# A change to a kernel

A Trainium2 kernel in raw Bass. Each change is traced through the code before it is run; then its result is given, and at the end why.

## The inputs

The reference program's inputs, by name, type and shape:

~~~text
x: float32 [4096, 512]
adj: int32 [4096, 4096]
L0_gnn_W: float32 [8, 512, 64]
L0_gnn_a1: float32 [8, 64]
L0_gnn_a2: float32 [8, 64]
L1_gnn_W: float32 [512, 512]
L1_gnn_a: float32 [1, 8, 128]
L2_gnn_W: float32 [512, 512]
L2_gnn_a_l: float32 [4, 128]
L2_gnn_a_r: float32 [4, 128]
L3_gnn_w_self: float32 [512, 512]
L3_gnn_w_neigh: float32 [512, 512]
~~~

## The kernel

This version passes the check below. Parts that the changes do not touch are left out, as marked.

~~~python
import concourse.bass as bass
from concourse import mybir
from contextlib import ExitStack
F32 = mybir.dt.float32
BF16 = mybir.dt.bfloat16
F16 = mybir.dt.float16
I32 = mybir.dt.int32
ALU = mybir.AluOpType
ACT = mybir.ActivationFunctionType
AX = mybir.AxisListType
N = 4096
F = 512
P = 128
NC = N // P
KC = F // P
EPS = 1e-5
SLOPE = 0.2
VSCALE = 512.0
ONE = 1
# ... lines 20 to 29 left out
        self.H = heads
        self.D = F // heads
# ... lines 32 to 38 left out
def load_adjacency(nc, adj, mask, mask_dram, ident_bf):
    ctx = ExitStack()
    with ctx:
        raw = [ctx.enter_context(nc.sbuf_tensor(f"adj_raw{b}", [P, N], I32)) for b in range(2)]
        one = [ctx.enter_context(nc.sbuf_tensor(f"adj_one{b}", [P, N], BF16)) for b in range(2)]
        G = 4
        odd = [ctx.enter_context(nc.sbuf_tensor(f"adj_odd{b}", [P, NC // 2, G * P], BF16)) for b in range(2)]
        turned = [[ctx.enter_context(nc.psum_tensor(f"adj_turned{b}{g}", [P, 8, P], BF16)) for g in range(4)]
                  for b in range(2)]
        sems = []
        def sem(name):
            sems.append(nc.alloc_semaphore(name))
            return sems[-1]
# ... lines 52 to 61 left out
        def _(sp):
            with sp.Fori(0, NC // 2) as t:
                for b in range(2):
                    sp.wait_ge(converted[b], ONE + t)
                    sp.dma_start(raw[b][:, :], adj[bass.ds((2 * t + b) * P, P), :]).then_inc(loaded[b], 16)
        @block.vector
        def _(dve):
            with dve.Fori(0, NC // 2) as t:
                for b in range(2):
# ... lines 71 to 74 left out
                    for g in range(2):
                        dve.wait_ge(bank_turned[b], ONE + 4 * t + g + 1)
                        nc.vector.tensor_copy(mask[:, 8 * g:8 * g + 8, bass.ds((2 * t + b) * P, P)],
                                              turned[b][g][:, :, :]).then_inc(kept[b], 1)
        @block.scalar
        def _(act):
            with act.Fori(0, NC // (2 * G)) as t:
                for s in range(2):
                    act.wait_ge(stored[s], ONE + 16 * t)
                    for c in range(G):
                        b = c % 2
                        for g in range(2, 4):
                            act.wait_ge(bank_turned[b], ONE + 4 * (4 * t + 2 * s + c // 2) + g + 1)
                            nc.scalar.activation(odd[s][:, 8 * (g - 2):8 * (g - 2) + 8, c * P:(c + 1) * P],
                                                 turned[b][g][:, :, :], ACT.Copy).then_inc(staged[b], 1)
# ... lines 90 to 92 left out
            for s in range(2):
                act.wait_ge(stored[s], ONE + 16 * (NC // (2 * G)))
        @block.tensor
        def _(pe):
            with pe.Fori(0, NC // 2) as t:
                for b in range(2):
# ... lines 99 to 101 left out
                    for g in range(4):
                        for c in range(8):
                            j = (2 * (8 * (g % 2) + c) + g // 2) * P
                            last = nc.tensor.transpose(turned[b][g][:, c, :], one[b][:, j:j + P], ident_bf[:, :])
                        last.then_inc(bank_turned[b], 1)
    free_semaphores(nc, sems)
class Norm:
    def __init__(self, nc, sb, sem, G):
        self.nc, self.G = nc, G
# ... lines 111 to 118 left out
        self.step = sem("norm_step")
        self.STEPS = G + 10
        self.ve_ready, self.ln_done, self.rs0_ready = sem("ve_ready"), sem("ln_done"), sem("rs0_ready")
        self.ready = sem("x_ready")
    def rows(self, dve, g, x, b):
        nc, G, step, base = self.nc, self.G, self.step, ONE + self.STEPS * g
        st, mt = self.stats, self.mt
        for c in range(G):
            nc.vector.bn_stats(st[:, c, :], x[:, b, c, :]).then_inc(step, 1)
        dve.wait_ge(self.ready, ONE + G * g)
        dve.wait_ge(step, base + G)
        nc.vector.tensor_tensor(mt[:, 0, :], st[:, :, 1], st[:, :, 4], ALU.subtract).then_inc(step, 1)
        nc.vector.tensor_tensor(mt[:, 1, :], st[:, :, 1], st[:, :, 4], ALU.add).then_inc(step, 1)
        nc.vector.tensor_tensor(mt[:, 2, :], st[:, :, 2], st[:, :, 5], ALU.add).then_inc(step, 1)
        dve.wait_ge(step, base + G + 3)
        nc.vector.tensor_tensor(mt[:, 3, :], mt[:, 0, :], mt[:, 0, :], ALU.mult).then_inc(step, 1)
        nc.vector.tensor_scalar(mt[:, 4, :], mt[:, 2, :], 1.0 / F, EPS, ALU.mult, ALU.add).then_inc(step, 1)
        nc.vector.tensor_scalar(self.mean[:, :], mt[:, 1, :], 0.5, None, ALU.mult).then_inc(step, 1)
        dve.wait_ge(step, base + G + 6)
        nc.vector.scalar_tensor_tensor(self.ve[:, :], mt[:, 3, :], 0.25, mt[:, 4, :], ALU.mult, ALU.add).then_inc(self.ve_ready, 1)
        dve.wait_ge(self.rs0_ready, ONE + g + 1)
        nc.vector.tensor_tensor(self.rt[:, 0, :], self.rs0[:, :], self.rs0[:, :], ALU.mult).then_inc(step, 1)
        dve.wait_ge(step, base + G + 6 + 1)
        nc.vector.tensor_tensor(self.rt[:, 1, :], self.rt[:, 0, :], self.ve[:, :], ALU.mult).then_inc(step, 1)
        dve.wait_ge(step, base + G + 6 + 2)
        nc.vector.tensor_scalar(self.rt[:, 2, :], self.rt[:, 1, :], -0.5, 1.5, ALU.mult, ALU.add).then_inc(step, 1)
        dve.wait_ge(step, base + G + 6 + 3)
        nc.vector.tensor_tensor(self.rs[:, :], self.rt[:, 2, :], self.rs0[:, :], ALU.mult).then_inc(step, 1)
        dve.wait_ge(step, base + G + 6 + 4)
        for c in range(G):
            nc.vector.tensor_scalar(x[:, b, c, :], x[:, b, c, :], self.mean[:, c:c + 1], self.rs[:, c:c + 1],
                                    ALU.subtract, ALU.mult).then_inc(self.ready, 1)
    def rsqrt(self, act, g):
        act.wait_ge(self.ve_ready, ONE + g + 1)
        self.nc.scalar.activation(self.lnv[:, :], self.ve[:, :], ACT.Ln).then_inc(self.ln_done, 1)
        act.wait_ge(self.ln_done, ONE + g + 1)
        self.nc.scalar.activation(self.rs0[:, :], self.lnv[:, :], ACT.Exp, scale=-0.5).then_inc(self.rs0_ready, 1)
def add_elu(nc, dve, g, xg, og, neg, sems):
    dve.wait_ge(sems["added"], ONE + 2 * g)
    nc.vector.tensor_scalar(neg[:, :, :], og, 0.0, None, ALU.min).then_inc(sems["neg"], 1)
    nc.vector.scalar_tensor_tensor(xg, og, 0.0, xg, ALU.max, ALU.add).then_inc(sems["added"], 1)
    dve.wait_ge(sems["exp"], ONE + g + 1)
    dve.wait_ge(sems["added"], ONE + 2 * g + 1)
    nc.vector.scalar_tensor_tensor(xg, neg[:, :, :], -1.0, xg, ALU.add, ALU.add).then_inc(sems["added"], 1)
def prepare(nc, lay, number, x_in, attn, elu, w, a_src, a_dst, x_out, v_dram, f1_dram, cols, ident):
    H, D = lay.H, lay.D
    f12, beta, ndelta, rowf = cols
    G = 4
    NG = NC // G
    ln = attn is not None
    LOADS = 16 * (2 if ln else 1)
    ctx = ExitStack()
    with ctx:
        def sb(name, shape, dt):
            return ctx.enter_context(nc.sbuf_tensor(f"{name}_{number}", shape, dt))
        def ps(name, shape, dt):
            return ctx.enter_context(nc.psum_tensor(f"{name}_{number}", shape, dt))
        sems = []
        def sem(name):
            sems.append(nc.alloc_semaphore(f"{name}_{number}"))
# ... lines 179 to 185 stand in the diff
            o = sb("o", [P, 2, G, F], F32)
            neg = wa_tmp
# ... lines 188 to 218 stand in the diff
        block = ctx.enter_context(nc.Block())
# ... lines 220 to 229 stand in the diff
                    .then_inc(w_loaded, 16)
# ... lines 231 to 244 stand in the diff
            dve.wait_ge(a_loaded, ONE + 32)
            for k in range(2):
                nc.vector.tensor_tensor(wa_tmp[:, :, :], w_sb[:, :, :],
                                        a_bc[:, k:k + 1, :].to_broadcast([P, KC, F]), ALU.mult).then_inc(wa_step, 1)
                dve.wait_ge(wa_step, ONE + 2 * k + 1)
                nc.vector.tensor_reduce(wa[:, :, k * H:(k + 1) * H],
# ... lines 251 to 257 stand in the diff
                    add_elu(nc, dve, g, xg, og, neg, eluw)
                else:
# ... lines 260 to 267 stand in the diff
                nc.vector.tensor_copy(beta[:, bass.ds(G * g, G), :, 0:H], ebr[:, :, :, :]).then_inc(rho_step, 1)
                dve.wait_ge(rho_step, ONE + 4 * g + 3)
# ... lines 270 to 309 stand in the diff
            dve.wait_ge(rf_step, ONE + 4)
# ... lines 311 to 386 stand in the diff
                    elif c == 0:
                        pe.wait_ge(x_loaded[b], ONE + LOADS * r + LOADS)
                    if c < 2:
                        pe.wait_ge(xT_ready, ONE + G * g)
                    else:
                        pe.wait_ge(xT_ready, ONE + G * g + c - 1)
# ... lines 393 to 420 stand in the diff
    f12, beta, ndelta, rowf = cols
    D1 = D + 1
    NB = CB // CPB
    BLOCKS = H * NIB
    U = 4
    ROUNDS = NC // U
    ctx = ExitStack()
    with ctx:
        def sb(name, shape, dt):
            return ctx.enter_context(nc.sbuf_tensor(f"{name}_{number}", shape, dt))
        sems = []
        def sem(name):
            sems.append(nc.alloc_semaphore(f"{name}_{number}"))
            return sems[-1]
        val = sb("val", [P, NC, VW], F16)
        f1b = [sb(f"f1b{b}", [P, 1, IB], F32) for b in range(2)]
        odd = [sb(f"odd{k}", [P, IB], BF16) for k in range(U // 2)]
        y = [sb(f"y{u}", [P, IB], BF16) for u in range(U)]
        S = [sb(f"S{b}", [P, IB], BF16) for b in range(2)]
        T = [sb(f"T{b}", [P, IB], BF16) for b in range(2)]
        part = sb("part", [P, 2, NB, CPB, D1], F32)
        res = part[:, 1, :, :, :].rearrange("p n q d -> p (n q d)")[:, 0:CB * D]
        rden = sb("rden", [P, NB, CPB], F32)
        acc = ctx.enter_context(nc.psum_tensor(f"acc_{number}", [P, NB, 512], F32))
# ... lines 445 to 455 left out
        v_v = v_dram[:, 0:H * VW].rearrange("(q c p) m -> q p c m", c=U, p=P)
        out_v = attn.rearrange("(b c p) f -> b p c f", c=CB, p=P)
        @block.sync
        def _(sp):
            def f1_load(h, ib, b):
                sp.dma_start(f1b[b][:, :, :], f1_dram[bass.ds(h, 1), ib * IB:(ib + 1) * IB].partition_broadcast(P))\
                    .then_inc(f1_loaded[b], 16)
            def v_load(h, q):
                sp.dma_start(val[:, bass.ds(q * U, U), :], v_v[q][:, :, bass.ds(h * VW, VW)])\
                    .then_inc(v_last_loaded if isinstance(q, int) and q == ROUNDS - 1 else v_loaded, 16)
            def odd_loads(m, ib, jq):
                for k in range(U // 2):
                    sp.wait_ge(z_ready[2 * k + 1], ONE + m * ROUNDS + jq)
                    sp.dma_start(odd[k][:, :], mask_dram[2 * jq + k][:, ib * IB:(ib + 1) * IB])\
                        .then_inc(odd_loaded[k], 16)
            def next_values(h, m, q):
                for u in range(U):
                    sp.wait_ge(st_used[u], ONE + m * ROUNDS + q + 1)
                v_load(h + 1, q)
            def store(h, ib, m):
                sp.wait_ge(res_ready, ONE + m + 1)
                sp.dma_start(out_v[ib][:, :, bass.ds(h * D, D)], res.rearrange("p (c d) -> p c d", c=CB)).then_inc(res_stored, 16)
            def head(h, first, last):
                for ib in range(NIB):
                    m = h * NIB + ib
                    odd_loads(m, ib, 1)
                    if not (first and ib == 0):
                        if ib == 0:
                            next_values(h - 1, m - 1, ROUNDS - 1)
                            store(h - 1, NIB - 1, m - 1)
                        else:
                            store(h, ib - 1, m - 1)
                        if not (last and ib == NIB - 1):
                            for u in range(U):
                                sp.wait_ge(y_ready[u], ONE + ROUNDS * m)
# ... lines 491 to 494 left out
                    with sp.Fori(2, ROUNDS) as jq:
                        odd_loads(m, ib, jq)
                        if ib == NIB - 1 and not last:
                            next_values(h, m, jq - 2)
                    if not (last and ib == NIB - 1):
# ... lines 500 to 508 left out
            with sp.Fori(1, H - 1) as h:
                head(h, False, False)
            head(H - 1, False, True)
            store(H - 1, NIB - 1, BLOCKS - 1)
            sp.wait_ge(res_stored, ONE + 16 * BLOCKS)
        @block.scalar
        def _(act):
            AHEAD = 2
            def sign(m, s, jq, u):
# ... lines 518 to 520 left out
                nc.scalar.activation(y[u][:, :], f1b[s][:, 0, :], ACT.Sign, bias=f12[:, U * jq + u, bass.ds(H + h, 1)])\
                    .then_inc(y_ready[u], 1)
            def t_part(m, jq):
# ... lines 524 to 526 left out
                nc.scalar.activation(T[u % 2][:, :], y[u][:, :], ACT.Relu, scale=ndelta[:, U * jq + u, bass.ds(h, 1)])\
                    .then_inc(t_ready[u], 1)
            def rounds(m, s, last):
# ... lines 530 to 614 left out
        def _(pe):
            def sums(m, jq):
                R = m * ROUNDS + jq
                for u in range(U):
                    for k, (M, ready) in enumerate(((S, s_ready), (T, t_ready))):
                        pe.wait_ge(ready[u], ONE + R + 1)
                        for c in range(CB):
                            at = (2 * (c % CPB) + k) * D1
                            for part_of in range(2):
                                v0 = (2 * k + part_of) * D1
                                last = nc.tensor.matmul(acc[:, c // CPB, at:at + D1], M[u % 2][:, c * P:(c + 1) * P],
# ... lines 626 to 639 left out
def last_layer(nc, x_in, attn, w_self, w_neigh, mask, mask_dram, y_dram, x_dram, out, ident, ident_bf):
    number = 3
    G = 4
    NG = NC // G
    ctx = ExitStack()
    with ctx:
        def sb(name, shape, dt):
            return ctx.enter_context(nc.sbuf_tensor(f"{name}_{number}", shape, dt))
# ... lines 648 to 653 left out
def self_product(nc, G, NG, x_in, attn, w_self, w_neigh, y_dram, x_dram, ident, r_bc, x0):
    ctx = ExitStack()
    with ctx:
        def sb(name, shape, dt):
            return ctx.enter_context(nc.sbuf_tensor(f"{name}_3a", shape, dt))
        def ps(name, shape, dt):
            return ctx.enter_context(nc.psum_tensor(f"{name}_3a", shape, dt))
        sems = []
        def sem(name):
            sems.append(nc.alloc_semaphore(f"{name}_3a"))
            return sems[-1]
# ... lines 665 to 670 left out
        neg = sb("neg", [P, G, F], F32)
        xT = sb("xT", [P, 2, KC, P], F32)
        ys = sb("ys", [P, 2, F], F32)
        norm = Norm(nc, sb, sem, G)
        eluw = {k: sem(f"elu_{k}") for k in ("neg", "exp", "added")}
        pT = [ps(f"pT{b}", [P, KC, P], F32) for b in range(2)]
        pW = [ps(f"pW{b}", [P, F], F32) for b in range(2)]
        w_loaded, rn_ready, rnb_ready, r_done, r_copied = (sem(n) for n in ("w_loaded", "rn_ready", "rnb_ready", "r_done", "r_copied"))
        w_turned, wT_ready = sem("w_turned"), sem("wT_ready")
        x_loaded = [sem(f"x_loaded{b}") for b in range(2)]
        x_stored = [sem(f"x_stored{b}") for b in range(2)]
        x0_ready = sem("x0_ready")
        turned = [sem(f"turned{b}") for b in range(2)]
        xT_ready, y_done, y_copied = sem("xT_ready"), sem("y_done"), sem("y_copied")
# ... lines 685 to 687 left out
        x_v = x_in.rearrange("(g c p) f -> g p c f", c=G, p=P)
        o_v = attn.rearrange("(g c p) f -> g p c f", c=G, p=P)
        xo_v = x_dram.rearrange("(g c p) f -> g p c f", c=G, p=P)
# ... lines 691 to 718 left out
        def _(act):
# ... lines 720 to 723 left out
            def products(g, r, b):
                act.wait_ge(x0_ready, ONE + g + 1)
                act.dma_start(xo_v[g], x[:, b, :, :]).then_inc(x_stored[b], 16)
                for c in range(G):
                    act.wait_ge(turned[b], ONE + G * r + c + 1)
                    act.wait_ge(y_done, ONE + G * g + c - 1 if c else ONE + G * g)
                    nc.scalar.activation(xT[:, c % 2, :, :], pT[c % 2][:, :, :], ACT.Copy).then_inc(xT_ready, 1)
                    act.wait_ge(y_done, ONE + G * g + c + 1)
                    act.wait_ge(y_stored[c % 2], ONE + 16 * (2 * g + c // 2))
                    nc.scalar.activation(ys[:, c % 2, :], pW[c % 2][:, :], ACT.Copy).then_inc(y_copied, 1)
                    act.wait_ge(y_copied, ONE + G * g + c + 1)
                    act.dma_start(y_v[G * g + c], ys[:, c % 2, :]).then_inc(y_stored[c % 2], 16)
# ... lines 736 to 753 left out
        def _(pe):
            pe.wait_ge(w_loaded, ONE + 32)
            for c in range(KC):
                if c >= 2:
                    pe.wait_ge(wT_ready, ONE + c - 1)
                for k in range(KC):
                    last = nc.tensor.transpose(pT[c % 2][:, k, :], w_rows[:, 0, k, c * P:(c + 1) * P], ident[:, :])
                last.then_inc(w_turned, 1)
            pe.wait_ge(rnb_ready, ONE + 1)
            for c in range(KC):
                last = nc.tensor.matmul(pW[0][:, c * P:(c + 1) * P], rn_b[:, c, :], ident[:, :], start=True, stop=True)
# ... lines 765 to 767 left out
            with pe.Fori(0, NG // 2) as r:
                for b in range(2):
                    g = 2 * r + b
                    for c in range(G):
# ... lines 772 to 776 left out
                        for kc in range(KC):
                            last = nc.tensor.transpose(pT[c % 2][:, kc, :], x[:, b, c, kc * P:(kc + 1) * P], ident[:, :])
# ... lines 779 to 784 left out
                        for kc in range(KC):
                            last = nc.tensor.matmul(pW[c % 2][:, :], xT[:, c % 2, kc, :], wT[:, kc, :],
# ... lines 787 to 789 left out
def neighbour_sums(nc, mask, mask_dram, ident_bf, x0, s_col):
    ctx = ExitStack()
    with ctx:
        def sb(name, shape, dt):
            return ctx.enter_context(nc.sbuf_tensor(f"{name}_3b", shape, dt))
        sems = []
        def sem(name):
            sems.append(nc.alloc_semaphore(f"{name}_3b"))
            return sems[-1]
# ... lines 799 to 801 left out
        acc = ctx.enter_context(nc.psum_tensor("acc_3b", [P, NC, 16], F32))
# ... lines 803 to 814 left out
        def _(dve):
# ... lines 816 to 821 left out
            nc.vector.tensor_tensor(rest[:, 1, :], rest[:, 0, :], parts[:, :, 1], ALU.subtract).then_inc(split, 1)
            dve.wait_ge(split, ONE + 4)
            nc.vector.tensor_copy(parts[:, :, 2], rest[:, 1, :]).then_inc(split, 1)
            for b in range(2):
                dve.wait_ge(used[b], ONE + NC // 4)
            nc.vector.tensor_reduce(s_col[:, :], acc[:, :, 0:3], AX.X, ALU.add).then_inc(summed, 1)
        @block.tensor
        def _(pe):
            def chunk(stationary, j):
                for c in range(NC):
                    last = nc.tensor.matmul(acc[:, c, 0:3], stationary[:, c * P:(c + 1) * P], parts[:, j, :],
                                            start=False, stop=False, skip_group_check=True)
                return last
            nc.tensor.matmul(acc[:, NC - 1, 14:16], ident_bf[:, :], ident_bf[:, 0:2], start=True, stop=True, skip_group_check=True)
            pe.wait_ge(split, ONE + 5)
            with pe.Fori(0, NC // 4) as t:
# ... lines 838 to 842 left out
def combine(nc, G, NG, y_dram, x_dram, r_bc, s_col, out):
    ctx = ExitStack()
    with ctx:
        def sb(name, shape, dt):
            return ctx.enter_context(nc.sbuf_tensor(f"{name}_3c", shape, dt))
        sems = []
        def sem(name):
            sems.append(nc.alloc_semaphore(f"{name}_3c"))
            return sems[-1]
        x = sb("x", [P, 2, G, F], F32)
        y = sb("y", [P, 2, G, F], F32)
        norm = Norm(nc, sb, sem, G)
# ... lines 855 to 859 left out
        x_v = x_dram.rearrange("(g c p) f -> g p c f", c=G, p=P)
# ... lines 861 to 863 left out
        def _(sp):
            with sp.Fori(0, NG // 2) as r:
                for b in range(2):
                    sp.wait_ge(stored[b], ONE + 16 * r)
                    sp.dma_start(x[:, b, :, :], x_v[2 * r + b]).then_inc(loaded[b], 16)
                    sp.dma_start(y[:, b, :, :], y_v[2 * r + b]).then_inc(loaded[b], 16)
        @block.scalar
        def _(act):
            with act.Fori(0, NG // 2) as r:
                for b in range(2):
                    g = 2 * r + b
                    norm.rsqrt(act, g)
                    act.wait_ge(norm.ready, ONE + G * g + G)
                    act.dma_start(out_v[g], x[:, b, :, :]).then_inc(stored[b], 16)
            for b in range(2):
                act.wait_ge(stored[b], ONE + 16 * (NG // 2))
        @block.vector
        def _(dve):
            with dve.Fori(0, NG // 2) as r:
                for b in range(2):
                    g = 2 * r + b
                    dve.wait_ge(loaded[b], ONE + 32 * r + 32)
                    for c in range(G):
                        nc.vector.scalar_tensor_tensor(y[:, b, c, :], r_bc[:, :], s_col[:, bass.ds(G * g + c, 1)],
                                                       y[:, b, c, :], ALU.mult, ALU.add).then_inc(y_step, 1)
# ... lines 889 to 892 left out
                    norm.rows(dve, g, x, b)
    free_semaphores(nc, sems)
def gat_kernel(nc, x, adj, W0, a1, a2, W1, a, W2, a_l, a_r, w_self, w_neigh, out):
    def dram(name, shape, dt):
        return nc.dram_tensor(name, shape, dt, kind="Internal").ap()
    f1_dram = dram("f1_rows", (8, N), F32)
    v_dram = dram("values", (N, 8 * 4 * 65), F16)
    attn = dram("attended", (N, F), F32)
    mask_dram = dram("mask_odd", (NC // 2, P, N), BF16)
    y_dram = dram("self_products", (N, F), F32)
    rows = [dram(f"rows{k}", (N, F), F32) for k in range(2)]
    ctx = ExitStack()
    with ctx:
        def sb(name, shape, dt):
            return ctx.enter_context(nc.sbuf_tensor(name, shape, dt))
        mask = sb("mask", [P, NC // 2, N], BF16)
        f12 = sb("f12", [P, NC, 16], F32)
        beta = sb("beta", [P, NC, 2, 8], BF16)
        rowf = sb("rowf", [P, NC, 16], F32)
        ndelta = sb("ndelta", [P, NC, 8], F32)
        ident = sb("ident", [P, P], F32)
        ident_bf = sb("ident_bf", [P, P], BF16)
        cols = (f12, beta, ndelta, rowf)
        made = ctx.enter_context(nc.semaphore("ident_made"))
        with nc.Block() as block:
            @block.gpsimd
            def _(pool):
                nc.gpsimd.memset(ident[:, :], 0.0).then_inc(made, 1)
                nc.gpsimd.memset(ident_bf[:, :], 0.0).then_inc(made, 1)
                pool.wait_ge(made, 2)
                for m in (ident, ident_bf):
                    nc.gpsimd.affine_select(out=m[:, :], in_=m[:, :], compare_op=ALU.not_equal, fill=1.0, base=0,
                                            pattern=[[-1, P]], channel_multiplier=1).then_inc(made, 1)
                pool.wait_ge(made, 4)
        eight, four = Layer(8), Layer(4)
        load_adjacency(nc, adj, mask, mask_dram, ident_bf)
        w0 = [W0[:, k * P:(k + 1) * P, :].rearrange("h k o -> k h o") for k in range(KC)]
        w1 = [W1[k * P:(k + 1) * P, :] for k in range(KC)]
        w2 = [W2[k * P:(k + 1) * P, :] for k in range(KC)]
        flat = [a1.rearrange("h o -> (h o)"), a2.rearrange("h o -> (h o)")]
        prepare(nc, eight, 0, x, None, False, w0, *flat, None, v_dram, f1_dram, cols, ident)
        attend(nc, eight, 0, mask, mask_dram, v_dram, f1_dram, attn, cols, ident_bf)
        flat = [a[0, :, k * 64:(k + 1) * 64] for k in range(2)]
        prepare(nc, eight, 1, x, attn, False, w1, *flat, rows[0], v_dram, f1_dram, cols, ident)
        attend(nc, eight, 1, mask, mask_dram, v_dram, f1_dram, attn, cols, ident_bf)
        flat = [m.rearrange("h o -> (h o)") for m in (a_l, a_r)]
        prepare(nc, four, 2, rows[0], attn, True, w2, *flat, rows[1], v_dram, f1_dram, cols, ident)
        attend(nc, four, 2, mask, mask_dram, v_dram, f1_dram, attn, cols, ident_bf)
        last_layer(nc, rows[1], attn, w_self, w_neigh, mask, mask_dram, y_dram, rows[0], out, ident, ident_bf)
_INS = ['x', 'adj', 'L0_gnn_W', 'L0_gnn_a1', 'L0_gnn_a2', 'L1_gnn_W', 'L1_gnn_a', 'L2_gnn_W', 'L2_gnn_a_l', 'L2_gnn_a_r',
        'L3_gnn_w_self', 'L3_gnn_w_neigh']
def kernel(**inputs):
    import numpy as np
# ... lines 946 to 952 stand in the diff
        arrays[f"in_{name}"] = a
        args.append(nc.dram_tensor(f"in_{name}", a.shape, mybir.dt.from_np(a.dtype), kind="ExternalInput").ap())
    args.append(nc.dram_tensor("out_0", (N, F), F32, kind="ExternalOutput").ap())
    gat_kernel(nc, *args)
    r = run_bass_kernel_spmd(nc, [arrays], core_ids=[0])
    return r.results[0]["out_0"]
~~~

## The check

Each version is built for the chip and then run in the instruction-level simulator with its race detector on. The run must end, and the outputs must be finite and agree with the reference within bounds. A version can fail by a data race, a semaphore race, a deadlock, NaN or inf, wrong values, a read of memory that it has not written, or a refusal by the build. The simulator fills memory that was never written with NaN and refuses most reads of bytes that still belong to an earlier tile. The race detector takes semaphore waits and drains, with what follows from them, as order. Queue order serves between TensorE's matmuls and transposes, except in the row-tile case below; on another engine it does not order a compute instruction's write after an earlier compute instruction's read, whatever the distance. It also counts as data races, when nothing orders them, two engines on one PSUM bank and 32-partition quadrant, reads included; two matmuls from different row tiles of one tiling mode into one bank and quadrant; and two Pool instructions in which different Q7 cores both read or both write the same 16 partitions, the cores being counted from each operand's start partition. A wait on an engine's compute instruction covers its earlier compute instructions. Most reads of SBUF or PSUM bytes last written under another tensor's name are refused, padding included.

## Change 1, to the kernel above

~~~diff
--- before.py
+++ after.py
@@ -179,7 +179,6 @@
             return sems[-1]
         w_sb = sb("w_sb", [P, KC, F], F32)
         wa_tmp = sb("wa_tmp", [P, KC, F], F32)
-        a_bc = sb("a_bc", [P, 2, F], F32)
         wa = sb("wa", [P, KC, 2 * H], F32)
         x = sb("x", [P, 2, G, F], F32)
         if ln:
@@ -188,31 +187,34 @@
             norm = Norm(nc, sb, sem, G)
             eluw = {k: sem(f"elu_{k}") for k in ("neg", "exp", "added")}
             x_ready = norm.ready
-        xT = sb("xT", [P, G, KC, P], F32)
-        fst = sb("fst", [P, G, 2 * H], F32)
-        fT = sb("fT", [2 * H, G, P], I32)
+        xT = sb("xT", [P, 2, G, KC, P], F32)
+        frows = sb("frows", [2 * H, G * P], F32)
+        f1out = sb("f1out", [2 * H, G * P], I32)
         ebd = sb("ebd", [P, G, 2, H], F32)
         ebr = sb("ebr", [P, G, 2, H], BF16)
         rec = sb("rec", [P, G, 2, H], F32)
         rho = sb("rho", [P, G, 2, H], F32)
         vf = [sb(f"vf{b}", [P, H, 2, D + 1], F32) for b in range(2)]
         vh = [sb(f"vh{b}", [P, H, 2, 2, D + 1], F16) for b in range(2)]
-        rfm = sb("rfm", [P, NC, H, 2], F32)
+        spare = [t[:, :, :, :].rearrange("p h k d -> p (h k d)") for t in vf]
+        a_bc = spare[0][:, 0:2 * F].rearrange("p (k f) -> p k f", k=2)
+        rfm = spare[1][:, 0:NC * H * 2].rearrange("p (c h k) -> p c h k", c=NC, h=H)
         pT = [ps(f"pT{b}", [P, KC, P], F32) for b in range(2)]
         pW = [ps(f"pW{c}", [P, F], F32) for c in range(G)]
-        pF = ps("pF", [P, G, P], F32)[:, :, 0:2 * H]
-        pFT_f = ps("pFT", [P, G, P], F32)[0:2 * H, :, :]
-        pFT = pFT_f.bitcast(I32)
+        pR = ps("pR", [P, G * P], F32)[0:2 * H, :]
+        pC = ps("pC", [P, G, P], F32)[:, :, 0:2 * H]
         w_loaded, a_loaded = sem("w_loaded"), sem("a_loaded")
-        wa_step, wa_ready = sem("wa_step"), sem("wa_ready")
+        wa_step = sem("wa_step")
         x_loaded = [sem(f"x_loaded{b}") for b in range(2)]
         x_stored = [sem(f"x_stored{b}") for b in range(2)]
         turned = [sem(f"turned{b}") for b in range(2)]
         xT_ready = sem("xT_ready")
-        f_done, f_copied = sem("f_done"), sem("f_copied")
-        fT_done, fT_copied, fT_stored = sem("fT_done"), sem("fT_copied"), sem("fT_stored")
-        wx_done, rho_step, v_ready = sem("wx_done"), sem("rho_step"), sem("v_ready")
-        high_ready, low_ready = sem("high_ready"), sem("low_ready")
+        pR_done, frows_ready, f1_ready, f1_stored = sem("pR_done"), sem("frows_ready"), sem("f1_ready"), sem("f1_stored")
+        pC_done, cols_ready, rho_step = sem("pC_done"), sem("cols_ready"), sem("rho_step")
+        wx_done = sem("wx_done")
+        v_ready = [sem(f"v_ready{c}") for c in range(G)]
+        high_ready = [sem(f"high_ready{b}") for b in range(2)]
+        low_ready = [sem(f"low_ready{b}") for b in range(2)]
         v_stored = [sem(f"v_stored{b}") for b in range(2)]
         rf_step, rf_ready = sem("rf_step"), sem("rf_ready")
         start_at_one(nc, sems)
@@ -220,10 +222,44 @@
         x_v = x_in.rearrange("(g c p) f -> g p c f", c=G, p=P)
         o_v = attn.rearrange("(g c p) f -> g p c f", c=G, p=P) if ln else None
         xo_v = x_out.rearrange("(g c p) f -> g p c f", c=G, p=P) if ln else None
-        f1_v = f1_dram[0:H, :].rearrange("h (g c p) -> g h c p", c=G, p=P)
+        f1_v = f1_dram[0:H, :].rearrange("h (g i) -> g h i", i=G * P)
         v_v = v_dram[:, 0:H * lay.VW].rearrange("(c p) m -> c p m", p=P)
+        def later(r, b, k):
+            return r + (b + k) // 2, (b + k) % 2
         @block.sync
         def _(sp):
+            def load(r, b):
+                sp.dma_start(x[:, b, :, :], x_v[2 * r + b]).then_inc(x_loaded[b], 16)
+                if ln:
+                    sp.dma_start(o[:, b, :, :], o_v[2 * r + b]).then_inc(x_loaded[b], 16)
+            def reload(r, b):
+                sp.wait_ge(turned[b], ONE + G * r)
+                if ln:
+                    sp.wait_ge(x_stored[b], ONE + 16 * r)
+                load(r, b)
+            def store_rows(r, b):
+                if ln:
+                    sp.wait_ge(x_ready, ONE + G * (2 * r + b) + G)
+                    sp.dma_start(xo_v[2 * r + b], x[:, b, :, :]).then_inc(x_stored[b], 16)
+            def store_f1(r, b):
+                sp.wait_ge(f1_ready, ONE + 2 * r + b + 1)
+                sp.dma_start(f1_v[2 * r + b], f1out[0:H, :].bitcast(F32)).then_inc(f1_stored, 16)
+            def store_values(r, b, c):
+                g = 2 * r + b
+                sp.wait_ge(low_ready[c % 2], ONE + 2 * g + c // 2 + 1)
+                sp.dma_start(v_v[G * g + c], vh[c % 2][:, :, :, :, :].rearrange("p h k s d -> p (h k s d)"))\
+                    .then_inc(v_stored[c % 2], 16)
+            def step(r, b, left):
+                if left >= 3:
+                    reload(*later(r, b, 3))
+                if left >= 2:
+                    store_rows(*later(r, b, 2))
+                store_values(r, b, 0)
+                store_values(r, b, 1)
+                if left >= 1:
+                    store_f1(*later(r, b, 1))
+                store_values(r, b, 2)
+                store_values(r, b, 3)
             for kc in range(KC):
                 dst = w_sb[:, kc, :]
                 sp.dma_start(dst if len(w[kc].shape) == 2 else dst.rearrange("p (h o) -> p h o", h=H), w[kc])\
@@ -231,14 +267,23 @@
             for k, a in enumerate((a_src, a_dst)):
                 dst = a_bc[:, k, :] if len(a.shape) == 1 else a_bc[:, k, :].rearrange("p (h o) -> p h o", h=H)
                 sp.dma_start(dst, a.partition_broadcast(P)).then_inc(a_loaded, 16)
-            with sp.Fori(0, NG // 2) as r:
-                for b in range(2):
-                    sp.wait_ge(turned[b], ONE + G * r)
-                    if ln:
-                        sp.wait_ge(x_stored[b], ONE + 16 * r)
-                    sp.dma_start(x[:, b, :, :], x_v[2 * r + b]).then_inc(x_loaded[b], 16)
-                    if ln:
-                        sp.dma_start(o[:, b, :, :], o_v[2 * r + b]).then_inc(x_loaded[b], 16)
+            load(0, 0)
+            load(0, 1)
+            store_rows(0, 0)
+            reload(1, 0)
+            store_rows(0, 1)
+            store_f1(0, 0)
+            with sp.Fori(0, NG // 2 - 2) as r:
+                for b in range(2):
+                    step(r, b, 3)
+            for g in range(NG - 4, NG):
+                step(g // 2, g % 2, NG - 1 - g)
+            if ln:
+                for b in range(2):
+                    sp.wait_ge(x_stored[b], ONE + 16 * (NG // 2))
+            sp.wait_ge(f1_stored, ONE + 16 * NG)
+            for b in range(2):
+                sp.wait_ge(v_stored[b], ONE + 16 * (NC // 2))
         @block.vector
         def _(dve):
             dve.wait_ge(w_loaded, ONE + 16 * KC)
@@ -251,7 +296,10 @@
                                         wa_tmp[:, :, :].rearrange("p k (h o) -> p k h o", h=H), AX.X, ALU.add)\
                     .then_inc(wa_step, 1)
                 dve.wait_ge(wa_step, ONE + 2 * k + 2)
-            def layernorm(g, r, b):
+            def layernorm(r, b):
+                if not ln:
+                    return
+                g = 2 * r + b
                 dve.wait_ge(x_loaded[b], ONE + LOADS * r + LOADS)
                 xg, og = x[:, b, :, :], o[:, b, :, :]
                 if elu:
@@ -260,8 +308,14 @@
                     nc.vector.tensor_tensor(xg, og, xg, ALU.add).then_inc(eluw["added"], 2)
                 dve.wait_ge(eluw["added"], ONE + 2 * g + 2)
                 norm.rows(dve, g, x, b)
-            def values(g):
-                dve.wait_ge(f_copied, ONE + 4 * g + 4)
+            def f1_rows(r, b):
+                g = 2 * r + b
+                dve.wait_ge(frows_ready, ONE + g + 1)
+                dve.wait_ge(f1_stored, ONE + 16 * g)
+                nc.vector.tensor_scalar(f1out[:, :], frows[:, :].bitcast(I32), -2, None, ALU.bitwise_and).then_inc(f1_ready, 1)
+            def factors(r, b):
+                g = 2 * r + b
+                dve.wait_ge(cols_ready, ONE + 3 * g + 3)
                 nc.vector.tensor_copy(ebr[:, :, :, :], ebd[:, :, :, :]).then_inc(rho_step, 1)
                 dve.wait_ge(rho_step, ONE + 4 * g + 1)
                 nc.vector.reciprocal(rec[:, :, :, :], ebr[:, :, :, :]).then_inc(rho_step, 1)
@@ -270,40 +324,41 @@
                 nc.vector.scalar_tensor_tensor(rho[:, :, :, :], ebd[:, :, :, :], VSCALE, rec[:, :, :, :],
                                                ALU.mult, ALU.mult).then_inc(rho_step, 1)
                 dve.wait_ge(rho_step, ONE + 4 * g + 4)
-                for c in range(G):
-                    b = c % 2
-                    if c >= 2:
-                        dve.wait_ge(high_ready, ONE + G * g + c - 1)
-                        dve.wait_ge(low_ready, ONE + G * g + c - 1)
-                    else:
-                        dve.wait_ge(low_ready, ONE + G * g)
-                        dve.wait_ge(high_ready, ONE + G * g)
-                    nc.vector.tensor_copy(vf[b][:, :, :, D:D + 1],
-                                          rho[:, c, :, :].rearrange("p k (h o) -> p h k o", o=1)).then_inc(v_ready, 1)
-                    dve.wait_ge(wx_done, ONE + G * g + c + 1)
-                    for k in range(2):
-                        nc.vector.tensor_tensor(vf[b][:, :, k, 0:D], pW[c][:, :].rearrange("p (h o) -> p h o", h=H),
-                                                rho[:, c, k, :].rearrange("p (h o) -> p h o", o=1).to_broadcast([P, H, D]), ALU.mult)\
-                            .then_inc(v_ready, 1)
-                dve.wait_ge(fT_done, ONE + g + 1)
-                dve.wait_ge(fT_stored, ONE + 16 * g)
-                nc.vector.tensor_scalar(fT[:, :, :], pFT, -2, None, ALU.bitwise_and).then_inc(fT_copied, 1)
-            if ln:
-                layernorm(0, 0, 0)
-                with dve.Fori(0, NG // 2 - 1) as r:
-                    layernorm(2 * r + 1, r, 1)
-                    values(2 * r)
-                    layernorm(2 * r + 2, r + 1, 0)
-                    values(2 * r + 1)
-                layernorm(NG - 1, NG // 2 - 1, 1)
-                values(NG - 2)
-                values(NG - 1)
-            else:
-                with dve.Fori(0, NG) as g:
-                    values(g)
+            def values(r, b, c):
+                g, s = 2 * r + b, c % 2
+                dve.wait_ge(high_ready[s], ONE + 2 * g + c // 2)
+                dve.wait_ge(low_ready[s], ONE + 2 * g + c // 2)
+                nc.vector.tensor_copy(vf[s][:, :, :, D:D + 1],
+                                      rho[:, c, :, :].rearrange("p k (h o) -> p h k o", o=1)).then_inc(v_ready[c], 1)
+                dve.wait_ge(wx_done, ONE + G * g + c + 1)
+                for k in range(2):
+                    nc.vector.tensor_tensor(vf[s][:, :, k, 0:D], pW[c][:, :].rearrange("p (h o) -> p h o", h=H),
+                                            rho[:, c, k, :].rearrange("p (h o) -> p h o", o=1).to_broadcast([P, H, D]), ALU.mult)\
+                        .then_inc(v_ready[c], 1)
+            def step(r, b, left):
+                if left >= 2:
+                    layernorm(*later(r, b, 2))
+                factors(r, b)
+                values(r, b, 0)
+                values(r, b, 1)
+                if left >= 1:
+                    f1_rows(*later(r, b, 1))
+                values(r, b, 2)
+                values(r, b, 3)
+            layernorm(0, 0)
+            layernorm(0, 1)
+            f1_rows(0, 0)
+            with dve.Fori(0, NG // 2 - 1) as r:
+                for b in range(2):
+                    step(r, b, 2)
+            for b in range(2):
+                step(NG // 2 - 1, b, 1 - b)
+            for s in range(2):
+                dve.wait_ge(high_ready[s], ONE + NC // 2)
+                dve.wait_ge(low_ready[s], ONE + NC // 2)
             f1 = f12[:, :, 0:H]
-            for k, s in enumerate((1.0 - SLOPE, SLOPE - 1.0)):
-                nc.vector.tensor_scalar(rfm[:, :, :, k], f1, s, 0.0, ALU.mult, ALU.min).then_inc(rf_step, 1)
+            for k, m in enumerate((1.0 - SLOPE, SLOPE - 1.0)):
+                nc.vector.tensor_scalar(rfm[:, :, :, k], f1, m, 0.0, ALU.mult, ALU.min).then_inc(rf_step, 1)
             f2 = f12[:, :, H:2 * H]
             nc.vector.tensor_scalar(f2, f2, TINY, None, ALU.add).then_inc(rf_step, 1)
             nc.vector.tensor_scalar(ndelta[:, :, 0:H], beta[:, :, 1, 0:H], -1.0, None, ALU.mult).then_inc(rf_step, 1)
@@ -311,76 +366,73 @@
             nc.vector.tensor_scalar(f2.bitcast(I32), f2.bitcast(I32), 1, None, ALU.bitwise_or).then_inc(rf_step, 1)
         @block.scalar
         def _(act):
-            def rsqrt(g):
+            def rsqrt(r, b):
+                if not ln:
+                    return
                 if elu:
-                    act.wait_ge(eluw["neg"], ONE + g + 1)
+                    act.wait_ge(eluw["neg"], ONE + 2 * r + b + 1)
                     nc.scalar.activation(neg[:, :, :], neg[:, :, :], ACT.Exp).then_inc(eluw["exp"], 1)
-                norm.rsqrt(act, g)
-            def turn(g, r, b):
-                act.wait_ge(wx_done, ONE + G * g)
+                norm.rsqrt(act, 2 * r + b)
+            def rows_out(r, b):
                 for c in range(G):
+                    if c == 0 and not (isinstance(r, int) and r == 0):
+                        act.wait_ge(wx_done, ONE + G * (2 * r + b) - G)
                     act.wait_ge(turned[b], ONE + G * r + c + 1)
-                    nc.scalar.activation(xT[:, c, :, :], pT[c % 2][:, :, :], ACT.Copy).then_inc(xT_ready, 1)
-                act.wait_ge(f_done, ONE + g + 1)
-                act.wait_ge(fT_done, ONE + g)
-                nc.scalar.activation(fst[:, :, :], pF, ACT.Copy).then_inc(f_copied, 1)
-                nc.scalar.activation(f12[:, bass.ds(G * g, G), 0:2 * H], pF, ACT.Copy).then_inc(f_copied, 1)
+                    nc.scalar.activation(xT[:, b, c, :, :], pT[c % 2][:, :, :], ACT.Copy).then_inc(xT_ready, 1)
+            def scores_out(r, b):
+                g = 2 * r + b
+                act.wait_ge(pR_done, ONE + g + 1)
+                act.wait_ge(pC_done, ONE + g)
+                act.wait_ge(f1_ready, ONE + g)
+                nc.scalar.activation(frows[:, :], pR, ACT.Copy).then_inc(frows_ready, 1)
+            def columns_out(r, b):
+                g = 2 * r + b
+                act.wait_ge(pC_done, ONE + g + 1)
                 act.wait_ge(rho_step, ONE + 4 * g)
-                nc.scalar.activation(ebd[:, :, 0, :], pF[:, :, H:2 * H], ACT.Exp).then_inc(f_copied, 1)
-                nc.scalar.activation(ebd[:, :, 1, :], pF[:, :, H:2 * H], ACT.Exp, scale=SLOPE).then_inc(f_copied, 1)
-            def high(g):
-                def store(c):
-                    act.wait_ge(low_ready, ONE + G * g + c + 1)
-                    act.dma_start(v_v[G * g + c], vh[c % 2][:, :, :, :, :].rearrange("p h k s d -> p (h k s d)"))\
-                        .then_inc(v_stored[c % 2], 16)
-                for c in range(G):
-                    b = c % 2
-                    act.wait_ge(v_stored[b], ONE + 16 * (2 * g + c // 2))
-                    act.wait_ge(v_ready, ONE + 3 * (G * g + c) + 3)
-                    nc.scalar.activation(vh[b][:, :, :, 0, :], vf[b][:, :, :, :], ACT.Copy).then_inc(high_ready, 1)
-                    if c:
-                        store(c - 1)
-                store(G - 1)
-                act.wait_ge(fT_copied, ONE + g + 1)
-                act.dma_start(f1_v[g], fT[0:H, :, :].bitcast(F32)).then_inc(fT_stored, 16)
-            def store_rows(g, r, b):
-                act.wait_ge(x_ready, ONE + G * (g + 1))
-                act.dma_start(xo_v[g], x[:, b, :, :]).then_inc(x_stored[b], 16)
-            def rows(g, r, b):
-                if ln:
-                    rsqrt(g)
-                    store_rows(g, r, b)
-            rows(0, 0, 0)
-            turn(0, 0, 0)
+                nc.scalar.activation(ebd[:, :, 0, :], pC[:, :, H:2 * H], ACT.Exp).then_inc(cols_ready, 1)
+                nc.scalar.activation(ebd[:, :, 1, :], pC[:, :, H:2 * H], ACT.Exp, scale=SLOPE).then_inc(cols_ready, 1)
+                nc.scalar.activation(f12[:, bass.ds(G * g, G), 0:2 * H], pC, ACT.Copy).then_inc(cols_ready, 1)
+            def high(r, b, c):
+                g, s = 2 * r + b, c % 2
+                act.wait_ge(v_stored[s], ONE + 16 * (2 * g + c // 2))
+                act.wait_ge(v_ready[c], ONE + 3 * g + 3)
+                nc.scalar.activation(vh[s][:, :, :, 0, :], vf[s][:, :, :, :], ACT.Copy).then_inc(high_ready[s], 1)
+            def step(r, b, left):
+                if left >= 1:
+                    rows_out(*later(r, b, 1))
+                if left >= 2:
+                    rsqrt(*later(r, b, 2))
+                high(r, b, 0)
+                high(r, b, 1)
+                if left >= 1:
+                    scores_out(*later(r, b, 1))
+                high(r, b, 2)
+                high(r, b, 3)
+                if left >= 1:
+                    columns_out(*later(r, b, 1))
+            rsqrt(0, 0)
+            rows_out(0, 0)
+            rsqrt(0, 1)
+            scores_out(0, 0)
+            columns_out(0, 0)
             with act.Fori(0, NG // 2 - 1) as r:
-                rows(2 * r + 1, r, 1)
-                high(2 * r)
-                turn(2 * r + 1, r, 1)
-                rows(2 * r + 2, r + 1, 0)
-                high(2 * r + 1)
-                turn(2 * r + 2, r + 1, 0)
-            rows(NG - 1, NG // 2 - 1, 1)
-            high(NG - 2)
-            turn(NG - 1, NG // 2 - 1, 1)
-            high(NG - 1)
-            if ln:
-                for b in range(2):
-                    act.wait_ge(x_stored[b], ONE + 16 * (NG // 2))
-            act.wait_ge(fT_stored, ONE + 16 * NG)
+                for b in range(2):
+                    step(r, b, 2)
             for b in range(2):
-                act.wait_ge(v_stored[b], ONE + 16 * (NC // 2))
+                step(NG // 2 - 1, b, 1 - b)
             act.wait_ge(rf_step, ONE + 5)
-            nc.scalar.activation(rowf[:, :, 0:2 * H], rfm[:, :, :, :].rearrange("p c h k -> p c (h k)"), ACT.Exp).then_inc(rf_ready, 1)
+            nc.scalar.activation(rowf[:, :, 0:2 * H], rfm.rearrange("p c h k -> p c (h k)"), ACT.Exp).then_inc(rf_ready, 1)
         @block.gpsimd
         def _(pool):
             with pool.Fori(0, NC // 2) as t:
-                for b in range(2):
-                    pool.wait_ge(high_ready, ONE + 2 * t + b + 1)
-                    nc.gpsimd.tensor_tensor(vh[b][:, :, :, 1, :], vf[b][:, :, :, :], vh[b][:, :, :, 0, :], ALU.subtract)\
-                        .then_inc(low_ready, 1)
+                for s in range(2):
+                    pool.wait_ge(high_ready[s], ONE + t + 1)
+                    nc.gpsimd.tensor_tensor(vh[s][:, :, :, 1, :], vf[s][:, :, :, :], vh[s][:, :, :, 0, :], ALU.subtract)\
+                        .then_inc(low_ready[s], 1)
         @block.tensor
         def _(pe):
-            def group(g, r, b):
+            def turn(r, b):
+                g = 2 * r + b
                 for c in range(G):
                     if ln:
                         pe.wait_ge(x_ready, ONE + G * g + c + 1)
@@ -393,28 +445,47 @@
                     for kc in range(KC):
                         last = nc.tensor.transpose(pT[c % 2][:, kc, :], x[:, b, c, kc * P:(kc + 1) * P], ident[:, :])
                     last.then_inc(turned[b], 1)
-                pe.wait_ge(f_copied, ONE + 4 * g)
+            def scores(r, b):
+                g = 2 * r + b
+                pe.wait_ge(xT_ready, ONE + G * g + G)
+                pe.wait_ge(frows_ready, ONE + g)
+                for kc in range(KC):
+                    last = nc.tensor.matmul(pR, wa[:, kc, :], xT[:, b, :, kc, :], start=kc == 0, stop=kc == KC - 1)
+                last.then_inc(pR_done, 1)
+            def columns(r, b):
+                g = 2 * r + b
+                pe.wait_ge(frows_ready, ONE + g + 1)
+                pe.wait_ge(cols_ready, ONE + 3 * g)
                 for c in range(G):
-                    pe.wait_ge(xT_ready, ONE + G * g + c + 1)
-                    for kc in range(KC):
-                        last = nc.tensor.matmul(pF[:, c, :], xT[:, c, kc, :], wa[:, kc, :], start=kc == 0, stop=kc == KC - 1)
-                last.then_inc(f_done, 1)
-                for c in range(G):
-                    if c == 0:
-                        pe.wait_ge(v_ready, ONE + 3 * G * g)
-                    for kc in range(KC):
-                        last = nc.tensor.matmul(pW[c][:, :], xT[:, c, kc, :], w_sb[:, kc, :],
-                                                start=kc == 0, stop=kc == KC - 1)
-                    last.then_inc(wx_done, 1)
-                pe.wait_ge(f_copied, ONE + 4 * g + 1)
-                pe.wait_ge(fT_copied, ONE + g)
-                for c in range(G):
-                    last = nc.tensor.transpose(pFT_f[:, c, :], fst[:, c, :], ident[:, :])
-                last.then_inc(fT_done, 1)
+                    last = nc.tensor.matmul(pC[:, c, :], frows[:, c * P:(c + 1) * P], ident[0:2 * H, 0:2 * H],
+                                            start=True, stop=True)
+                last.then_inc(pC_done, 1)
+            def products(r, b, c):
+                pe.wait_ge(v_ready[c], ONE + 3 * (2 * r + b))
+                for kc in range(KC):
+                    last = nc.tensor.matmul(pW[c][:, :], xT[:, b, c, kc, :], w_sb[:, kc, :],
+                                            start=kc == 0, stop=kc == KC - 1)
+                last.then_inc(wx_done, 1)
+            def step(r, b, left):
+                if left >= 1:
+                    turn(*later(r, b, 1))
+                products(r, b, 0)
+                products(r, b, 1)
+                if left >= 1:
+                    scores(*later(r, b, 1))
+                products(r, b, 2)
+                products(r, b, 3)
+                if left >= 1:
+                    columns(*later(r, b, 1))
             pe.wait_ge(wa_step, ONE + 4)
-            with pe.Fori(0, NG // 2) as r:
-                for b in range(2):
-                    group(2 * r + b, r, b)
+            turn(0, 0)
+            scores(0, 0)
+            columns(0, 0)
+            with pe.Fori(0, NG // 2 - 1) as r:
+                for b in range(2):
+                    step(r, b, 1)
+            for b in range(2):
+                step(NG // 2 - 1, b, 1 - b)
     free_semaphores(nc, sems)
 def attend(nc, lay, number, mask, mask_dram, v_dram, f1_dram, attn, cols, ident_bf):
     H, D, VW, IB, NIB, CB, CPB = lay.H, lay.D, lay.VW, lay.IB, lay.NIB, lay.CB, lay.CPB
@@ -946,7 +1017,7 @@
     import concourse.bacc as bacc
     from concourse.bass_utils import run_bass_kernel_spmd
     nc = bacc.Bacc("TRN2", target_bir_lowering=False, num_devices=1,
-                   dynamic_dma_scratch_size=4096)
+                   dynamic_dma_scratch_size=64)
     arrays, args = {}, []
     for name in _INS:
         a = np.ascontiguousarray(inputs[name])
~~~

### Trace

1. The hunks in order.
 - Allocation 1: `a_bc` loses its own tensor.
 - Allocation 2: `xT` doubles to two slots. `frows`, `f1out`, `pR` and `pC` replace `fst`, `fT`, `pF` and `pFT`. `a_bc` and `rfm` become views of `vf[0]` and `vf[1]`. `v_ready` is split per c, `high_ready` and `low_ready` per slot.
 - Sync: all stores move to SP, beside the loads, mostly through `later` and `step`.
 - Vector: `layernorm` runs two groups ahead. `f1_rows`, `factors` and `values` are separated.
 - Scalar: `rows_out`, `scores_out`, `columns_out` and `high` are interleaved.
 - Pool: per-slot counts.
 - Tensor: `turn`, `scores`, `columns`, `products`.
 - Build: scratch 4096 becomes 64.

2. SBUF bytes per partition at H=8.
 - Outer: 131072+2048+1024+2048+1024+512+256 = 137984.
 - `prepare`: w_sb 8192, wa_tmp 8192, wa 256, x 16384, o 16384, xT 16384, frows 2048, f1out 2048, ebd/ebr/rec/rho 896, vf 8320 twice over two slots counted together, vh 8320 in all.

3. Correction of the wording in step 2: one `vf` slot is 8·2·65·4 = 4160 bytes, so both are 8320. One `vh` slot is 8·2·2·65·2 = 4160, both 8320. The `prepare` sum is 87424. The norm tensors are partly unseen; the names used suggest about 304. Total about 225712 against 229376−64 = 229312. The old version held about 221872 under 225280, a margin of 3408; the new margin is 3600, so any small unseen extras that fitted before still fit. No Pool DMA is printed that would need the scratch.

4. PSUM: `pT` 2 banks, `pW` 4, `pR` 1, `pC` 1, so eight. ACT alone reads `pT`, `pR` and `pC`; DVE alone reads `pW[c]`. No bank has two reading engines.

5. Do the views fit and have the right bytes? At H=8 a `vf` slot has 1040 floats, at H=4 with D=128 it has 4·2·129 = 1032; `a_bc` takes 1024 and `rfm` at most 512. The `a_bc` bytes are loaded by SP and awaited by `a_loaded, ONE + 32`. DVE awaits `wa_step` 4 before `values` overwrites them. `rfm` is written after `high_ready[s]` and `low_ready[s]` reach `ONE + NC // 2`; each slot gets 16 increments, so every ACT and Pool read is over. All accesses use the same tensor.

6. Matmul operands. `pR` is 16 by 512: `wa[:, kc, :]` gives M=16, and `xT[:, b, :, kc, :]` is 128 by 4 by 128, 512 moving columns. The Trainium skill's TensorE page allows 128×512 for all dtypes, and output is one bank. `pC[:, c, :]` has K=16 from `frows` and `ident[0:2H, 0:2H]`, both at partition 0. Could `start=True` four times in one bank lose data? The PSUM page says `first_mm` clears bits, not data, and each is a whole group in its own columns. Row tiles: every write to the `pC` bank in this block comes from the same tile.

7. `xT` reuse. `rows_out(g)` waits `ONE + G * (2 * r + b) - G`, that is 4(g−1) products: groups 0 to g−2. Slot b was last read by g−2, whose `scores` precede its products on PE. At g=2, 4 products; at g=7, 24. `products(g)` carries no `xT_ready` wait; does anything supply one? `scores(g)`, earlier on PE, waited `ONE + G*g + G`. Closed.

8. `pT` keeps `xT_ready` at `ONE + G*g`, or `ONE + G*g + c - 1`, before each overwrite, with g=2r+b bound inside `turn`.

9. `frows`: `scores_out(g)` waits `pC_done` g and `f1_ready` g, so both readers of g−1 are finished. `pR` is rewritten only after `frows_ready` g, `pC` after `cols_ready` 3g. `f1out` waits `f1_stored` 16g.

10. `rho` is rewritten by `factors(g)` while `values(g−1,3)` read it on the same engine. Queue order does not serve there. `factors` waits `cols_ready` 3g+3, raised by ACT's `columns_out(g)`, which stands after `high(g−1,3)` with its wait `v_ready[3]` at 3(g−1)+3. That orders the read first. `ebd` is covered by `rho_step` 4g.

11. `vf[s]` use number 2g+c//2 waits that many highs and lows. `pW[c]` is rewritten after `v_ready[c]` 3g, all three DVE steps of the previous group. `vh[s]` waits `v_stored[s]`, and the store waits `low_ready[s]` at 2g+c//2+1. Pool's t runs 0..15 with `high_ready[s]` t+1: the same numbering.

12. SP coverage: the prologue loads groups 0, 1, 2; steps g=0..3 reload 3..6; g=4 has left=3 and reloads 7. `store_rows` covers 0 and 1, then g+2 up to 7. `store_f1` covers 0, then 1..7. No count is missed. `reload` waits `turned[b]` and, with `ln`, `x_stored[b]`, so the x slot is free; `o` was read before `x_ready`. The f1 and per-slot value stores are serialised by their producers' waits, so no two transfers share a count ambiguously.

13. Is there a cycle? Prologue: ACT `rsqrt(0)`, `rows_out(0)`, `rsqrt(1)`, `scores_out(0)` meet DVE norms 0 and 1 and PE `turn(0)`, `scores(0)`. SP reloads 2 once `turn(0)` and store 0 finish. Step 0: DVE norm 2 needs ACT `rsqrt(2)`, after `rows_out(1)`, fed by `turn(1)`. `values(0,0)` needs `products(0,0)`, which follow. `f1_rows(1)` needs `scores_out(1)`, after `high(0,1)`, whose values precede. `high(0,2)` needs `store_values(0,0)`; SP reaches it after `reload(3)` (`turn(1)` done) and `store_rows(2)` (norm 2 done). Step 1: norm 3 has its data already, and `rsqrt(3)` follows `rows_out(2)`, whose `wx_done` 4 is met. The middle repeats this; the tail only drops lookahead terms. Without `ln` the norm waits vanish. No cycle appears.

14. Norm state: `ve_ready`, `rs0_ready` and `ready` still chain consecutive groups, so `rs0` and `lnv` are not overwritten early. The masking `-2` now reads `frows` through a same-size bitcast, and `f1_v[g]` is H by 512, matching. Removed final waits reappear at the end of SP.

15. No fault was found. The riskiest access is the same-engine rewrite of `rho`, closed by `cols_ready, ONE + 3 * g + 3` through ACT's earlier `v_ready[3]` wait. Residual doubt lies with the builder's acceptance of a 64-byte scratch and of the three-dimensional moving operand against a flat `pR`. The forecast is a pass.

Verdict before the run: it passes the check (chance of passing: 82 in 100).

### Result

The version passed the check.

## Why change 1 passed

A near version failed with a data race:

~~~text
PsumBankConflict: PSUM bank conflict (core 0): DVE READ(pR_0) and the earlier Activation READ(pR_0) both use PSUM bank 6, partitions 0-31, and nothing orders them: the earlier instruction is Activation instruction #77 and engine DVE is only synchronized with Activation instructions through #76.
Prior Instruction I-899 : ACT Activation wait:S[pC_done_0]>=1 out=[dt.float32@frows_0_set:[[512, 16], [1, 512]]] in=[dt.float32@pR_0_set:[[512, 16], [1, 512]], 0, 1, 0] func=ActivationFunctionType.Copy  update:S[frows_ready_0]++1
[cut]
~~~

From that version to this one:

~~~diff
--- before.py
+++ after.py
@@ -311,7 +311,7 @@
             def f1_rows(r, b):
                 g = 2 * r + b
-                dve.wait_ge(pR_done, ONE + g + 1)
+                dve.wait_ge(frows_ready, ONE + g + 1)
                 dve.wait_ge(f1_stored, ONE + 16 * g)
-                nc.vector.tensor_scalar(f1out[:, :], pR.bitcast(I32), -2, None, ALU.bitwise_and).then_inc(f1_ready, 1)
+                nc.vector.tensor_scalar(f1out[:, :], frows[:, :].bitcast(I32), -2, None, ALU.bitwise_and).then_inc(f1_ready, 1)
             def factors(r, b):
                 g = 2 * r + b
@@ -384,4 +384,5 @@
                 act.wait_ge(pR_done, ONE + g + 1)
                 act.wait_ge(pC_done, ONE + g)
+                act.wait_ge(f1_ready, ONE + g)
                 nc.scalar.activation(frows[:, :], pR, ACT.Copy).then_inc(frows_ready, 1)
             def columns_out(r, b):
@@ -449,5 +450,4 @@
                 pe.wait_ge(xT_ready, ONE + G * g + G)
                 pe.wait_ge(frows_ready, ONE + g)
-                pe.wait_ge(f1_ready, ONE + g)
                 for kc in range(KC):
                     last = nc.tensor.matmul(pR, wa[:, kc, :], xT[:, b, :, kc, :], start=kc == 0, stop=kc == KC - 1)
~~~

The place most likely to break was the score bank `pR`. Two results come from it: the column factors and the masked rows for `f1_dram`. In this version only ScalarE reads the bank, through `nc.scalar.activation(frows[:, :], pR, ACT.Copy)`. VectorE takes the copy: `f1_rows` waits on `frows_ready` and masks `frows[:, :].bitcast(I32)` in SBUF.

In the near version `f1_rows` waited on `pR_done` and `f1_stored`, neither of which follows that group's ScalarE copy, and read `pR.bitcast(I32)` itself. ScalarE's copy waited on the same matmul, so both reads became ready together with nothing between them. The message names that pair: DVE READ(pR_0) and Activation READ(pR_0), bank 6, partitions 0-31. The PSUM page states the rule: two engines on one bank and quadrant collide, reads against reads included.

Moving the read carries a duty over to `frows`. Its next overwrite must follow the mask, so `act.wait_ge(f1_ready, ONE + g)` now stands before the copy. Dropping PE's own `f1_ready` wait is sound, since VectorE no longer reads `pR` and `frows_ready` at `ONE + g` covers its one reader.

On a chip. No chip run of this version is shown, and a pass in the simulator leaves that open.

The trace in hindsight. The forecast was right. Step 4 decided it with "ACT alone reads `pT`, `pR` and `pC`", and step 9 closed the reuse of `frows` by `pC_done` and `f1_ready`.

Step 2 is false in "vf 8320 twice over two slots counted together": both `vf` slots together take 8320 bytes, as step 3 corrects. The sum 87424 counts them once and recounts correctly.

Space rested partly on the norm tensors in left-out lines. The pass settles that doubt, along with the builder's acceptance of the 64-byte scratch and of the three-dimensional moving operand against `pR`.

To carry over. When a matmul result gains a second consumer, check whether two engines read its PSUM bank and quadrant without an order; if one reads an SBUF copy instead, check that the copy's next overwrite waits for that reader.
